# A change to a kernel

A Trainium2 kernel in raw Bass. Each change is traced through the code before it is run; then its result is given, and at the end why.

## The inputs

From the reference program:

~~~python
kernel_name = 'mk_vit_tower_cls_d1_tok_img768_r4_ffe6b0'
~~~

The reference program's inputs, by name, type and shape:

~~~text
x: float32 [8, 3, 128, 128]
cls_tok: float32 [1, 1, 192]
L0_tok_W: float32 [768, 192]
L0_tok_b: float32 [192]
L0_tok_positions: float32 [1, 192, 14, 14]
L0_tok_cls_embedding: float32 [1, 1, 192]
L0_attn_Wqr: float32 [192, 192]
L0_attn_Wqi: float32 [192, 192]
L0_attn_Wkr: float32 [192, 192]
L0_attn_Wki: float32 [192, 192]
L0_attn_Wv: float32 [192, 192]
L0_ffn_attn_q: float32 [4, 192, 768]
L0_ffn_attn_k: float32 [4, 192, 768]
L0_ffn_attn_v: float32 [4, 192, 768]
L0_ffn_attn_o: float32 [4, 768, 192]
L0_ffn_ffn_wi: float32 [4, 192, 768]
L0_ffn_ffn_wo: float32 [4, 768, 192]
L0_ffn_ln1: float32 [4, 192]
L0_ffn_ln2: float32 [4, 192]
L0_ffn_ln_f: float32 [192]
L0_ffn_rel_emb: float32 [32, 12]
L0_ffn_gate_w: float32 [2, 192, 8]
L0_ffn_moe_w1: float32 [2, 8, 192, 768]
L0_ffn_moe_w2: float32 [2, 8, 768, 192]
~~~

## The kernel

This version passes the check below. Parts that the changes do not touch are left out, as marked.

~~~python
from contextlib import ExitStack
import numpy as _np
import concourse.bass as bass
from concourse import mybir
ALU = mybir.AluOpType
ACT = mybir.ActivationFunctionType
AX_X = mybir.AxisListType.X
F32 = mybir.dt.float32
F32R = mybir.dt.float32r
BF16 = mybir.dt.bfloat16
U32 = mybir.dt.uint32
I32 = mybir.dt.int32
B, S = 8, 66
PATCHES = 64
D, TAIL = 192, 64
HALF_B = B // 2
NT = HALF_B * S
H, DK = 12, 64
HC, DC = 12, 16
F = 768
KT = F // 128
LAYERS, EXPERTS = 4, 8
MOE_LAYERS = (1, 3)
PATCH_K = 768 // 128
HG = H // 2
RT, RTN = 3, NT // 3
EPS_LN, EPS_RMS = 1e-5, 1e-6
WC = 3 * 2 * D
VEC_LOADS = 2 * 3
SMALL_LOADS = 3 + 3 * len(MOE_LAYERS) + 1
NVEC = 3 + 2 * LAYERS + 1
def blocks_of(layer):
    return 1 + (EXPERTS if layer in MOE_LAYERS else 0)
def stages():
    def y(hf, layer, blk):
        yield ("y_tail", hf, layer, blk)
        yield ("y_main", hf, layer, blk)
    def hid(hf, layer, blk):
        yield ("hid", hf, layer, blk, 0)
        yield ("hid", hf, layer, blk, 1)
    def o(hf, layer):
        yield ("o_tail", hf, layer)
        yield ("o_main", hf, layer)
    def split_block(layer, blk):
        yield ("split", None, "w1", layer, blk)
        yield ("split", None, "w2", layer, blk)
    def warm(n):
        yield ("warm", None, n)
    def qk(hf, layer):
        yield ("qk", hf, layer, 0)
        yield ("qk", hf, layer, 1)
    yield ("cls", 0)
# ... lines 53 to 116 left out
    for layer in range(LAYERS):
        last = blocks_of(layer) - 1
        if layer not in MOE_LAYERS:
# ... lines 120 to 175 left out
                    yield ("tp", 0, layer, b)
                if b == early == 0:
                    yield ("scores_end", 0, layer)
                yield ("scores", 1, layer, b)
                if b >= early:
                    yield ("pv", 0, layer, b)
                yield ("v", 1, layer, b)
            yield ("tp", 1, layer, 0)
            yield ("o_tail", 0, layer)
            yield ("pv", 1, layer, 0)
            yield ("tp", 1, layer, 1)
            yield ("scores_end", 1, layer)
            yield ("o_main", 0, layer)
            yield ("squares", 0, "ln2")
            yield from warm(1)
            yield ("pv", 1, layer, 1)
            yield ("tp", 1, layer, 2)
            yield ("norm", 0, "ln2", layer)
            yield ("pv", 1, layer, 2)
            yield ("tp", 1, layer, 3)
            yield from warm(3)
            yield ("scale", 0, "ln2", layer)
            yield ("pv", 1, layer, 3)
            yield from warm(6)
            yield from hid(0, layer, 0)
            yield ("split", None, "qkv", layer + 1, 0)
            yield from y(0, layer, 0)
            yield ("squares", 0, "ln1")
            yield ("o_tail", 1, layer)
            yield ("norm", 0, "ln1", layer + 1)
            yield ("split", None, "qkv", layer + 1, 1)
            yield from warm(4)
            yield ("scale", 0, "ln1", layer + 1)
            yield ("o_main", 1, layer)
            yield ("squares", 1, "ln2")
            continue
        yield ("qk", 0, layer, 0)
        yield ("norm", 1, "ln2", layer - 1)
        yield ("split", None, "qkv", layer, 2)
        yield ("qk", 0, layer, 1)
        yield ("scale", 1, "ln2", layer - 1)
        for b in range(HALF_B):
            yield ("scores", 0, layer, b)
            yield ("v", 0, layer, b)
            if b == 0:
                yield ("split", None, "o", layer, 0)
        yield from hid(1, layer - 1, 0)
        yield ("tp", 0, layer, 0)
        yield ("scores_end", 0, layer)
        yield ("y_tail", 1, layer - 1, 0)
        yield ("pv", 0, layer, 0)
        yield ("tp", 0, layer, 1)
        yield ("split", None, "w1", layer, 0)
        yield ("y_main", 1, layer - 1, 0)
        yield ("squares", 1, "ln1")
        yield from warm(2)
        yield ("pv", 0, layer, 1)
        yield ("tp", 0, layer, 2)
        yield ("norm", 1, "ln1", layer)
        yield from warm(2)
# ... lines 236 to 287 left out
        for blk in range(2, last + 1):
# ... lines 289 to 313 left out
class Tally:
    def __init__(self):
        self.n = 0
    def next(self):
        self.n += 1
        return self.n
def vit_tower(nc, patches, tok_w, pos, vecs, wcomplex, wvc, sign, onehot, rel_emb,
              attn_q, attn_k, attn_v, attn_o, ffn_wi, ffn_wo, gate_w, moe_w1, moe_w2, out):
    with ExitStack() as ctx:
        def sb(name, shape, dt=F32):
            return ctx.enter_context(nc.sbuf_tensor(name, shape, dt))
        def sem(name):
            return ctx.enter_context(nc.semaphore(name))
        hT = sb("hT", [128, 2, B * S])
        h1T = sb("h1T", [128, 2, B * S])
        wqkv = sb("wqkv", [128, 2, 3, 2, F], F32R)
        wo = sb("wo", [128, KT, 2 * D], F32R)
        w1_1 = sb("w1_1", [128, 2, 2, F], F32R)
        with nc.sbuf_tensor("rawcx", [128, 2, WC], F32) as rawcx:
# ... lines 333 to 336 left out
        xs = [sb(f"xs{i}", [128, 3, NT], F32R) for i in range(2)]
# ... lines 338 to 343 left out
        bias_rows = nc.dram_tensor("bias_rows", (H, 2 * S), F32, kind="Internal").ap()
        sq = sb("sq", [128, 2, NT])
# ... lines 346 to 351 left out
        mean_w = sb("mean_w", [128, 128])
        half_w = sb("half_w", [128, 128])
# ... lines 354 to 358 left out
        fold = sb("fold", [128, 128])
# ... lines 360 to 369 left out
        with nc.sbuf_tensor("cq_late", [128, 3, 3, NT], F32) as cq_late, \
                nc.sbuf_tensor("vc", [S, B, HC // 2, 3, DC], F32) as vc, \
                nc.sbuf_tensor("csq", [S, 2, 2, 3, 2 * S], F32) as csq, \
                nc.sbuf_tensor("probT_late", [S, 2, HG, S], F32) as probT_late:
# ... lines 374 to 377 left out
        CWB_AT = HALF_B * F
        def cwb_of(hf, e):
            at = hf * CWB_AT
            return cwb[:, at:at + NT * EXPERTS].rearrange("p (t e) -> p e t", e=EXPERTS)[:, e]
        cw_rows = nc.dram_tensor("cw_rows", (len(MOE_LAYERS), 2, NT, EXPERTS), F32, kind="Internal").ap()
# ... lines 383 to 395 left out
        def banks(name, n):
            return [ctx.enter_context(nc.psum_tensor(f"{name}{i}", [128, 512], F32)) for i in range(n)]
# ... lines 398 to 404 left out
        cx_hi, cx_split = sem("cx_hi"), sem("cx_split")
        chunk_hi = sem("chunk_hi")
        chunk_split = sem("chunk_split")
        pool_step, dve_step = sem("pool_step"), sem("dve_step")
        consts_ready = sem("consts_ready")
        a_full, a_free = sem("a_full"), sem("a_free")
        d_full, d_free = sem("d_full"), sem("d_free")
        s_full, s_free = sem("s_full"), sem("s_free")
        h1_ready = sem("h1_ready")
        sq_ready, rs_ready, x_ready = sem("sq_ready"), sem("rs_ready"), sem("x_ready")
        csq_free = sem("csq_free")
        sqrt_ready = sem("sqrt_ready")
        max_ready, sub_ready, exp_ready = sem("max_ready"), sem("sub_ready"), sem("exp_ready")
        rcp_ready, prob_ready = sem("rcp_ready"), sem("prob_ready")
        h_full, h_ready, h_free = sem("h_full"), sem("h_ready"), sem("h_free")
        cw_stored, cw_loaded = [sem("cw_stored0"), sem("cw_stored1")], [sem("cw_loaded0"), sem("cw_loaded1")]
        diff_ready, eg_ready, cw_ready = sem("diff_ready"), sem("eg_ready"), sem("cw_ready")
        out_ready, out_done = sem("out_ready"), sem("out_done")
        order = list(stages())
        chunks = [x[2:] for x in order if x[0] == "split"]
        FFN = [(layer, blk) for layer in range(LAYERS) for blk in range(blocks_of(layer))]
        def ffn_no(layer, blk):
            return FFN.index((layer, blk))
        def chunk_source(kind, layer, i):
            if kind == "qkv":
                return (attn_q, attn_k, attn_v)[i][layer]
            if kind == "o":
                return attn_o[layer]
            if i == 0:
                return (ffn_wi if kind == "w1" else ffn_wo)[layer]
            return (moe_w1 if kind == "w1" else moe_w2)[MOE_LAYERS.index(layer), i - 1]
        def rows_in(kind):
            return kind in ("qkv", "w1")
        def chunks_until(kind, layer, i):
            return chunks.index((kind, layer, i)) + 1
        A_GROUPS = {"cproj": 3, "cscores": 2, "ctp": 2, "qk": KT, "v": 2, "tp": 2}
        S_GROUPS = {"cscores": 2, "scores": 2}
        H_GROUPS = {"hid": KT // 2}
        D_GROUPS = {"emb": 1, "mean": 1, "bias": 1, "norm": 1, "scale": 1, "cvals": 1, "cpv": 1, "pv": 1,
                    "o_tail": 1, "o_main": 1, "fold": 1, "logits": 1, "y_tail": 1, "y_main": 1}
        def groups_after(table, stage):
            return sum(table.get(x[0], 0) for x in order[:order.index(stage) + 1])
        def x_ready_after(stage):
            return sum(x[0] == "scale" and x[2] in ("complex", "ln1", "ln2") for x in order[:order.index(stage) + 1])
        def roots_after(norm_stage):
            return sum(1 + (x[2] == "encoder") for x in order[:order.index(norm_stage) + 1] if x[0] == "norm")
        def bank_places():
            homes = {"a": pa, "s": ps, "h": [pa[0], ps[0], pa[1], ps[1], pa[2]]}
            freed = {"a": a_free, "s": s_free, "h": h_free}
            places, holder = {"a": [], "s": [], "h": []}, {}
            for x in order:
                for family, table in (("a", A_GROUPS), ("s", S_GROUPS), ("h", H_GROUPS)):
                    for _ in range(table.get(x[0], 0)):
                        n = len(places[family])
                        bank = homes[family][n % len(homes[family])]
                        places[family].append((bank, holder.get(id(bank))))
                        holder[id(bank)] = (freed[family], n + 1)
            return places
        places = bank_places()
        def hidden_after(y_stage, k):
            return groups_after(H_GROUPS, ("hid",) + y_stage[1:] + (1,)) - KT + k + 1
        def probs(u):
            return prob_late[:, u - HALF_B] if HALF_B <= u < B else prob[:, u % HALF_B]
        def chunk_places(c):
            kind, layer, i = chunks[c]
            slot = raw[:, c % 2, :]
            if rows_in(kind):
                w = wqkv[:, :, i] if kind == "qkv" else w1[ffn_no(layer, i) % 2]
                return slot.rearrange("p (a n) -> p a n", a=2), w[:, 0], w[:, 1]
            w = wo if kind == "o" else w2[ffn_no(layer, i) % 2]
            return slot[:, 0:KT * D].rearrange("p (k n) -> p k n", k=KT), w[:, :, 0:D], w[:, :, D:2 * D]
        block = ctx.enter_context(nc.Block())
        @block.sync
        def _(sp):
            sp.dma_start(tokw_sb[:, :, 0:D], tok_w.rearrange("(k p) n -> p k n", p=128)).then_inc(in_tok[0], 16)
            sp.dma_start(tokw_sb[:, :, D:256], tok_w.rearrange("(k p) n -> p k n", p=128)[:, :, 128:D]).then_inc(in_tok[0], 16)
            for hf in range(2):
                cols = slice(hf * HALF_B * PATCHES, (hf + 1) * HALF_B * PATCHES)
                sp.dma_start(patch_sb[:, :, cols], patches.rearrange("(k p) n -> p k n", p=128)[:, :, cols]).then_inc(in_tok[hf], 16)
            sp.dma_start(rawcx[:, 0, :], wcomplex[0:128]).then_inc(in_cx, 16)
            sp.dma_start(rawcx[0:TAIL, 1, :], wcomplex[128:D]).then_inc(in_cx, 16)
            sp.dma_start(rawcx[TAIL:128, 1, :], wcomplex[128:D]).then_inc(in_cx, 16)
            def load(c):
                kind, layer, i = chunks[c]
                src = chunk_source(kind, layer, i)
                slot = raw[:, c % 2, :]
                if rows_in(kind):
                    dst = slot.rearrange("p (a n) -> p a n", a=2)
                    sp.dma_start(dst[:, 0, :], src[0:128]).then_inc(raw_loaded[c % 2], 16)
                    sp.dma_start(dst[0:TAIL, 1, :], src[128:D]).then_inc(raw_loaded[c % 2], 16)
                    sp.dma_start(dst[TAIL:128, 1, :], src[128:D]).then_inc(raw_loaded[c % 2], 16)
                else:
                    sp.dma_start(slot[:, 0:KT * D].rearrange("p (k n) -> p k n", k=KT),
                                 src.rearrange("(k p) n -> p k n", p=128)).then_inc(raw_loaded[c % 2], 16)
            load(0)
            load(1)
            sp.wait_ge(d_free, groups_after(D_GROUPS, ("bias", 0)))
            sp.dma_start(bias_rows, bias_cols[:, :]).then_inc(bias_stored, 16)
            sp.wait_ge(bias_stored, 16)
            sp.dma_start(bias[:, :, :], bass.AP(bias_rows.tensor, 0, [[1, S], [2 * S, H], [1, S]])).then_inc(bias_loaded, 16)
            for c in range(2, len(chunks)):
                sp.wait_ge(chunk_split, c - 1)
                load(c)
            for hf in range(2):
                sp.wait_ge(out_ready, hf + 1)
                cols = slice(hf * NT, (hf + 1) * NT)
                sp.dma_start(out[0:128, cols], hT[:, 0, cols]).then_inc(out_done, 16)
                sp.dma_start(out[128:D, cols], hT[0:TAIL, 1, cols]).then_inc(out_done, 16)
            sp.wait_ge(out_done, 64)
        @block.gpsimd
        def _(pool):
            steps, chunk_no, subs, muls = Tally(), Tally(), Tally(), Tally()
            def diagonal(dst, base):
                return nc.gpsimd.affine_select(out=dst[:, :], in_=dst[:, :], compare_op=ALU.not_equal, fill=1.0,
                                               base=base, pattern=[[-1, 128]], channel_multiplier=1)
            def done(ins):
                ins.then_inc(pool_step, 1)
                pool.wait_ge(pool_step, steps.next())
            nc.gpsimd.memset(warm_w[:, :], 0.0)
            nc.gpsimd.memset(warm_x[:, :], 0.0)
# ... lines 525 to 531 left out
            done(diagonal(fold, TAIL))
            diagonal(fold, -TAIL).then_inc(consts_ready, 1)
            for e in range(EXPERTS):
                ins = nc.gpsimd.memset(iota[:, e:e + 1], float(e))
            ins.then_inc(consts_ready, 1)
            def low_parts():
# ... lines 538 to 547 left out
                for i, (whole, high, low) in enumerate(pieces):
                    ins = nc.gpsimd.tensor_tensor(low, whole, high.bitcast(F32), ALU.subtract)
                    if i + 1 < len(pieces):
                        done(ins)
                ins.then_inc(chunk_split, 1)
            def sub_max():
                u = subs.next() - 1
                p, m = probs(u), mx[:, u % B]
                pool.wait_ge(max_ready, u + 1)
                nc.gpsimd.tensor_tensor(p, p, m.unsqueeze(2).to_broadcast([S, H, S]), ALU.subtract).then_inc(sub_ready, 1)
            def scale_probs():
                u = muls.next() - 1
                p, r = probs(u), rc[:, u % B]
                pool.wait_ge(rcp_ready, u + 1)
                nc.gpsimd.tensor_tensor(p, p, r.unsqueeze(2).to_broadcast([S, H, S]), ALU.mult).then_inc(prob_ready, 1)
            def inverse_root(stage):
                pool.wait_ge(d_free, groups_after(D_GROUPS, stage))
                nc.gpsimd.tensor_tensor(rs[:, stage[1], :], var[:, :], exponent[:, :], ALU.pow).then_inc(rs_ready, 1)
                if stage[2] == "encoder":
                    nc.gpsimd.tensor_tensor(rs_enc[:, stage[1], :], var_enc[:, :], exponent[:, :], ALU.pow).then_inc(rs_ready, 1)
# ... lines 568 to 591 left out
        def _(pe):
            a_no, d_no, s_no, h_no, sq_no = (Tally() for _ in range(5))
            def next_bank(family, tally):
                bank, holder = places[family][tally.next() - 1]
                if holder:
                    pe.wait_ge(*holder)
                return bank
            def bank_a():
                return next_bank("a", a_no)
            def bank_s():
                return next_bank("s", s_no)
            def bank_h():
                return next_bank("h", h_no)
            def bank_d():
                g, n = d_no.next() - 1, len(pd)
                if g >= n:
                    pe.wait_ge(d_free, g - n + 1)
                return pd[g % n]
            def mm(out_ap, lhsT, rhs, first, last):
                return nc.tensor.matmul(out_ap, lhsT, rhs, start=first, stop=last)
            def product(out_ap, pairs, full):
                for n, (lhsT, rhs) in enumerate(pairs):
                    last = mm(out_ap, lhsT, rhs, n == 0, n == len(pairs) - 1)
                last.then_inc(full, 1)
            def split_pairs(w_hi, w_lo, x, cols):
                return [(w_hi[:, 0, cols], x[:, 0]), (w_hi[:, 0, cols], x[:, 1]), (w_lo[:, 0, cols], x[:, 0]),
                        (w_hi[:, 1, cols], x[:, 2]), (w_lo[:, 1, cols], x[:, 2])]
            def column_sums(src, full):
                product(bank_d()[:, 0:NT], [(mean_w[:, :], src[:, 0, :]), (half_w[:, :], src[:, 1, :])], full)
            def out_pairs(w, x, part):
                pairs = []
                for k in range(KT):
                    if part == "tail":
                        pairs += [(w[:, k, 128:256], x[:, 0, k]), (w[:, k, 128:256], x[:, 1, k])]
                    else:
                        pairs += [(w[:, k, 0:128], x[:, 0, k]), (w[:, k, 0:128], x[:, 1, k]), (w[:, k, 256:384], x[:, 0, k])]
                return pairs
            def half_cols(hf):
                return slice(hf * NT, (hf + 1) * NT)
            def transposes(u, g, bank, full):
                for j in range(HG):
                    last = nc.tensor.transpose(bank[0:S, j * S:(j + 1) * S], probs(u)[:, g * HG + j, :], ident[0:S, 0:S])
                last.then_inc(full, 1)
            pe.wait_ge(consts_ready, 2)
            for stage in order:
# ... lines 637 to 648 left out
                    g = d_no.n
                    if g >= len(pd):
                        pe.wait_ge(d_free, g - len(pd) + 1)
                    for _ in range(stage[2]):
                        mm(pd[g % len(pd)][:, :], warm_w[:, :], warm_x[:, :], True, True)
                elif name == "mean":
                    pe.wait_ge(d_free, groups_after(D_GROUPS, ("emb", hf, 1) if stage[2] == "tokens" else ("cpv", hf, HALF_B - 1)))
                    column_sums(hT[:, :, half_cols(hf)], d_full)
                elif name == "norm":
                    pe.wait_ge(sq_ready, sq_no.next())
                    bank = bank_d()
                    for r in range(RT):
                        cols = slice(r * RTN, (r + 1) * RTN)
                        mm(bank[0:RTN, r:r + 1], sq[:, 0, cols], mean_w[:, 0:1], True, False)
                        last = mm(bank[0:RTN, r:r + 1], sq[:, 1, cols], half_w[:, 0:1], False, True)
                    last.then_inc(d_full, 1)
                elif name == "scale":
                    kind, layer = stage[2:4]
                    both = kind == "encoder" or kind == "ln1" and layer == 0
                    pe.wait_ge(rs_ready, roots_after(("norm", hf, "encoder" if both else kind, layer)) - (both and kind == "ln1"))
                    root = rs_enc if kind == "encoder" else rs
                    bank = bank_d()
                    for r in range(RT):
                        last = mm(bank[:, r * RTN:(r + 1) * RTN], root[:, hf, r:r + 1].to_broadcast([RTN, 128]),
                                  ident[0:RTN, 0:RTN], True, True)
                    last.then_inc(d_full, 1)
                elif name == "cproj":
                    if stage[2] == 0:
                        pe.wait_ge(x_ready, x_ready_after(("scale", hf, "complex", 0)))
                        if hf == 0:
                            pe.wait_ge(cx_split, 1)
# ... lines 680 to 685 left out
                elif name == "cscores":
# ... lines 687 to 690 left out
                    for first, bank, full in ((0, bank_s, s_full), (2, bank_a, a_full)):
                        pair = [bank(), bank()]
                        for j in range(3):
                            for g in range(2):
                                row = slice(32 * (first + g), 32 * (first + g) + 32)
                                last = mm(pair[g][0:S, j * 2 * S:(j + 1) * 2 * S], cq[hf][row, 0, j, cols], cq[hf][row, 1:3, j, cols], True, True)
                                if j == 2:
                                    last.then_inc(full, 1)
                elif name == "ctp":
                    u = hf * HALF_B + stage[2]
# ... lines 701 to 703 left out
                elif name == "cpv":
# ... lines 705 to 707 left out
                    for a in range(2):
                        for odd in range(2):
                            for c in range(4):
                                q = 4 + c % 2 if a else c
                                h = 2 * q + odd
                                last = mm(bank[32 * c:32 * c + 32, a * S:(a + 1) * S], vc[:, u, q, odd:odd + 2, :],
                                          probTs[u % 2][:, h // HG, h % HG, :], odd == 0, odd == 1)
                    last.then_inc(d_full, 1)
                elif name == "qk":
                    layer, i = stage[2:4]
                    if i == 0:
                        pe.wait_ge(x_ready, x_ready_after(("scale", hf, "ln1", layer)))
                    pe.wait_ge(chunk_split, chunks_until("qkv", layer, i))
                    for m in range(KT):
                        product(bank_a()[:, 0:NT],
                                split_pairs(wqkv[:, 0, i], wqkv[:, 1, i], xs[hf], slice(m * 128, (m + 1) * 128)), a_full)
                elif name == "v":
                    b = stage[3]
                    pe.wait_ge(chunk_split, chunks_until("qkv", stage[2], 2))
                    for n in range(2):
                        cols = slice(n * F // 2, (n + 1) * F // 2)
                        tok = slice(b * S, (b + 1) * S)
                        pairs = split_pairs(wqkv[:, 0, 2], wqkv[:, 1, 2], xs[hf][:, :, tok], cols)
                        product(bank_a()[0:S, 0:F // 2], [(x, w) for w, x in pairs], a_full)
                elif name == "scores":
# ... lines 733 to 737 left out
                    for j in range(HG):
                        for g in range(2):
                            row = slice(DK * g, DK * g + DK)
                            last = mm(pair[g][0:S, j * S:(j + 1) * S], qk[row, 0, j, cols], qk[row, 1, j, cols], True, True)
                            if j == HG - 1:
                                last.then_inc(s_full, 1)
                elif name == "tp":
                    u = B * (stage[2] + 1) + hf * HALF_B + stage[3]
# ... lines 746 to 748 left out
                elif name == "pv":
# ... lines 750 to 753 left out
                    for g in range(2):
                        pe.wait_ge(a_free, groups_after(A_GROUPS, ("tp", hf, layer, b)) - 1 + g)
                        for h in range(g * HG, (g + 1) * HG):
                            at = DK * (h % 2)
                            last = mm(bank[at:at + DK, (h // 2) * S:(h // 2 + 1) * S], vtok[0:S, hf * HALF_B + b, h * DK:(h + 1) * DK],
                                      probT[:, g, h - g * HG, :], True, True)
                    last.then_inc(d_full, 1)
                elif name in ("o_tail", "o_main"):
                    layer = stage[2]
                    if name == "o_tail":
                        pe.wait_ge(chunk_split, chunks_until("o", layer, 0))
                        pe.wait_ge(d_free, groups_after(D_GROUPS, ("pv", hf, layer, HALF_B - 1)))
                    product(bank_d()[:, 0:NT], out_pairs(wo, wide[hf], name[2:]), d_full)
                elif name == "fold":
                    pe.wait_ge(d_free, groups_after(D_GROUPS, ("y_tail", hf, stage[2], EXPERTS)))
                    product(bank_d()[:, 0:NT], [(fold[:, :], cacc[:, hf, :])], d_full)
                elif name == "logits":
                    g = gate[:, MOE_LAYERS.index(stage[2])]
                    pe.wait_ge(x_ready, x_ready_after(("scale", hf, "ln2", stage[2])))
                    pe.wait_ge(small_ready, 2)
                    bank = bank_d()
                    for r in range(RT):
                        cols = slice(r * RTN, (r + 1) * RTN)
                        at = slice(r * EXPERTS, (r + 1) * EXPERTS)
                        mm(bank[0:RTN, at], xn[hf][:, 0, cols], g[:, 0, :], True, False)
                        last = mm(bank[0:RTN, at], xn[hf][:, 1, cols], g[:, 1, :], False, True)
                    last.then_inc(d_full, 1)
                elif name == "hid":
                    layer, blk, part = stage[2:5]
                    if blk == part == 0:
                        pe.wait_ge(x_ready, x_ready_after(("scale", hf, "ln2", layer)))
                    if part == 0:
                        pe.wait_ge(chunk_split, chunks_until("w1", layer, blk))
                    w = w1[ffn_no(layer, blk) % 2]
                    for m in range(part * KT // 2, (part + 1) * KT // 2):
                        product(bank_h()[:, 0:NT], split_pairs(w[:, 0], w[:, 1], xs[hf], slice(m * 128, (m + 1) * 128)), h_full)
                elif name in ("y_tail", "y_main"):
                    layer, blk = stage[2:4]
                    bank = bank_d()[:, 0:NT]
                    if name == "y_tail":
                        pe.wait_ge(chunk_split, chunks_until("w2", layer, blk))
                    pairs = out_pairs(w2[ffn_no(layer, blk) % 2], wide[hf], name[2:])
                    for n, (lhsT, rhs) in enumerate(pairs):
                        if name == "y_tail" and n % 2 == 0:
                            pe.wait_ge(h_free, hidden_after(stage, n // 2))
                        last = mm(bank, lhsT, rhs, n == 0, n == len(pairs) - 1)
                    last.then_inc(d_full, 1)
        @block.scalar
        def _(act):
            a_no, s_no, pair_no, subs, hid_no, diff_no, chunk_no = (Tally() for _ in range(7))
            loads = [0, 0]
            def bank_a():
                g = a_no.next() - 1
                act.wait_ge(a_full, g + 1)
                return places["a"][g][0]
            def copy_a(dst, sign=None):
                src = bank_a()[:, 0:NT]
                if sign is None:
                    nc.scalar.activation(dst, src, ACT.Copy).then_inc(a_free, 1)
                else:
                    nc.scalar.activation(dst, src, ACT.Identity, scale=sign).then_inc(a_free, 1)
            def copy_transposed(g):
                src = bank_a()[0:S, 0:HG * S].rearrange("p (h n) -> p h n", h=HG)
                nc.scalar.activation(probT[:, g], src, ACT.Copy).then_inc(a_free, 1)
            def exps():
                u = subs.next() - 1
                act.wait_ge(sub_ready, u + 1)
                nc.scalar.activation(probs(u), probs(u), ACT.Exp).then_inc(exp_ready, 1)
            def high_part():
# ... lines 823 to 826 left out
                if kind == "qkv" and layer:
                    act.wait_ge(a_full, groups_after(A_GROUPS, ("v", 1, layer - 1, HALF_B - 1)))
                elif kind == "o" and layer:
                    act.wait_ge(d_full, groups_after(D_GROUPS, ("o_main", 1, layer - 1)))
                elif kind in ("w1", "w2") and ffn_no(layer, i) == 1:
                    act.wait_ge(a_full, groups_after(A_GROUPS, ("cproj", 1, 2)))
                elif kind == "w1" and ffn_no(layer, i) >= 2:
                    act.wait_ge(h_full, groups_after(H_GROUPS, ("hid", 1) + FFN[ffn_no(layer, i) - 2] + (1,)))
                elif kind == "w2" and ffn_no(layer, i) >= 2:
                    act.wait_ge(d_full, groups_after(D_GROUPS, ("y_main", 1) + FFN[ffn_no(layer, i) - 2]))
                src, hi, lo = chunk_places(c)
                nc.scalar.activation(hi, src, ACT.Copy).then_inc(chunk_hi, 1)
            def squares(stage, at):
                hf, kind = stage[1:3]
                source = [x for x in order[:at] if x[0] in ("mean", "scale", "fold", "o_main", "y_main") and x[1] == hf][-1]
                before = [x for x in order[:at] if x[0] == "norm"]
                act.wait_ge(d_free, groups_after(D_GROUPS, source))
                if before:
                    act.wait_ge(d_full, groups_after(D_GROUPS, before[-1]))
                src = xn[hf][:, :, :] if kind in ("complex", "encoder") else hT[:, :, hf * NT:(hf + 1) * NT]
                nc.scalar.activation(sq[:, :, :], src, ACT.Square).then_inc(sq_ready, 1)
            act.dma_start(oneh_sb, onehot).then_inc(in_bias, 16)
            act.dma_start(rel_sb, rel_emb).then_inc(in_bias, 16)
            for dst, src, loaded in ((vec, vecs, in_vec), (posT, pos, in_vec), (wvc_sb, wvc, in_small)):
                act.dma_start(dst[:, 0, :], src[0:128]).then_inc(loaded, 16)
                act.dma_start(dst[0:TAIL, 1, :], src[128:D]).then_inc(loaded, 16)
                act.dma_start(dst[TAIL:128, 1, :], src[128:D]).then_inc(loaded, 16)
            act.dma_start(sgn[:, :], sign).then_inc(in_small, 16)
            for m in range(len(MOE_LAYERS)):
                act.dma_start(gate[:, m, 0, :], gate_w[m, 0:128]).then_inc(in_small, 16)
# ... lines 857 to 861 left out
            nc.scalar.activation(wcx[0], rawcx[:, :, :], ACT.Copy).then_inc(cx_hi, 1)
            act.wait_ge(in_small, 16 * SMALL_LOADS)
            nc.scalar.activation(wvc_sb[:, 1, :], wvc_sb[:, 1, :], ACT.Copy, scale=0.5).then_inc(small_ready, 1)
            nc.scalar.activation(gate[:, :, 1, :], gate[:, :, 1, :], ACT.Copy, scale=0.5).then_inc(small_ready, 1)
            for at, stage in enumerate(order):
                name, hf = stage[0:2]
                if name == "cproj":
                    for j in range(3):
                        copy_a(cq[hf][:, stage[2], j, :], sgn[:, 0:1] if stage[2] == 2 else None)
                elif name == "squares":
                    squares(stage, at)
                elif name == "sqrt_table":
                    nc.scalar.activation(gsc[0:1, 0, 0:1], mean_w[0:1, 0:1], ACT.Sqrt)
                elif name == "cscores":
                    for pair in range(2):
                        n = pair_no.next() - 1
                        if n >= 2:
                            act.wait_ge(csq_free, n - 1)
                        for g in range(2):
# ... lines 881 to 886 left out
                            nc.scalar.activation(csq[:, n % 2, g], bank[0:S, 0:6 * S].rearrange("p (j n) -> p j n", j=3),
                                                 ACT.Square).then_inc(free, 1)
                elif name == "croot":
                    u = hf * HALF_B + stage[2]
                    act.wait_ge(csq_free, 2 * (u + 1))
                    nc.scalar.activation(probs(u), probs(u), ACT.Sqrt, scale=1.0 / DC).then_inc(sqrt_ready, 1)
                elif name == "cexp":
                    exps()
# ... lines 895 to 901 left out
                elif name == "v":
                    layer, b = stage[2:4]
                    if b == 0 and layer - 1 in MOE_LAYERS:
                        act.wait_ge(d_free, groups_after(D_GROUPS, ("y_main", hf, layer - 1, EXPERTS)))
                    for n in range(2):
                        nc.scalar.activation(vtok[0:S, hf * HALF_B + b, n * F // 2:(n + 1) * F // 2], bank_a()[0:S, 0:F // 2],
# ... lines 908 to 916 left out
                elif name == "hid":
                    gate_fn = ACT.Gelu if stage[3] else ACT.Relu
                    for m in range(stage[4] * KT // 2, (stage[4] + 1) * KT // 2):
                        n = hid_no.next() - 1
                        bank = places["h"][n][0][:, 0:NT]
                        act.wait_ge(h_full, n + 1)
                        nc.scalar.activation(wide[hf][:, 0, m, :], bank, gate_fn)
                        nc.scalar.activation(bank, bank, gate_fn).then_inc(h_ready, 1)
                elif name == "logits":
                    act.wait_ge(diff_ready, diff_no.next())
                    nc.scalar.activation(gsc[:, :, 1:2], gsc[:, :, 0:1], ACT.Exp).then_inc(eg_ready, 1)
                elif name == "cw_out":
                    i = MOE_LAYERS.index(stage[2])
                    act.wait_ge(cw_ready, 2 * i + hf + 1)
                    act.dma_start(cw_rows[i, hf].rearrange("(r p) e -> p r e", r=RT), cw[:, hf, :, :]).then_inc(cw_stored[hf], 16)
                elif name == "cw_in":
                    i = MOE_LAYERS.index(stage[2])
                    act.wait_ge(cw_stored[hf], 16 * (i + 1))
                    row = cw_rows[i, hf].rearrange("t e -> (t e)").unsqueeze(0)
                    act.dma_start(cwb[:, hf * CWB_AT:hf * CWB_AT + NT * EXPERTS], row.to_broadcast([128, NT * EXPERTS])).then_inc(cw_loaded[hf], 16)
        @block.vector
        def _(dve):
            d_no, s_no, steps, maxes, sums = (Tally() for _ in range(5))
            hid_no, eg_no = (Tally() for _ in range(2))
            def done(ins):
                ins.then_inc(dve_step, 1)
                dve.wait_ge(dve_step, steps.next())
            def bank_d():
                g = d_no.next() - 1
                dve.wait_ge(d_full, g + 1)
                return pd[g % len(pd)]
            def bank_s():
                g = s_no.next() - 1
                dve.wait_ge(s_full, g + 1)
                return ps[g % 2]
            def half(t, hf):
                return t[:, :, hf * NT:(hf + 1) * NT]
            def max_of(u):
                nc.vector.tensor_reduce(mx[:, u % B], probs(u), AX_X, ALU.max).then_inc(max_ready, 1)
            def sum_of():
                u = sums.next() - 1
                dve.wait_ge(exp_ready, u + 1)
                done(nc.vector.tensor_reduce(rc[:, u % B], probs(u), AX_X, ALU.add))
                nc.vector.reciprocal(rc[:, u % B], rc[:, u % B]).then_inc(rcp_ready, 1)
            def split_x(hf, x):
                z = xs[hf]
                done(nc.vector.tensor_copy(z[:, 0:3:2, :], x[:, :, :]))
                nc.vector.tensor_tensor(z[:, 1, :], x[:, 0, :], z[:, 0, :].bitcast(F32), ALU.subtract)
                nc.vector.tensor_tensor(z[TAIL:128, 2, :], x[TAIL:128, 1, :], z[TAIL:128, 2, :].bitcast(F32),
                                        ALU.subtract).then_inc(x_ready, 1)
            def norm(stage):
                kind = stage[2]
                n = roots_after(stage) - 1 - (kind == "encoder")
                if n:
                    dve.wait_ge(rs_ready, n)
                sums = bank_d()[0:RTN, 0:RT]
                if kind == "encoder":
                    nc.vector.tensor_scalar(var_enc[:, :], sums, EPS_LN, None, ALU.add)
                    nc.vector.tensor_scalar(var[:, :], sums, 1.0 + EPS_RMS, EPS_RMS * EPS_LN, ALU.mult, ALU.add).then_inc(d_free, 1)
                else:
                    nc.vector.tensor_scalar(var[:, :], sums, EPS_LN if kind == "complex" else EPS_RMS, None, ALU.add).then_inc(d_free, 1)
            def scale(hf, kind, layer):
                h = half(hT, hf)
                bank = bank_d()
                if kind in ("complex", "encoder"):
                    r2 = bank[:, 0:NT].unsqueeze(1).to_broadcast([128, 2, NT])
                    dst = xn[hf][:, :, :] if kind == "complex" else h
                    if kind == "encoder":
                        dve.wait_ge(h1_ready, hf + 1)
                    nc.vector.tensor_tensor(dst, xn[hf][:, :, :], r2, ALU.mult).then_inc(d_free, 1)
                    dve.wait_ge(d_free, d_no.n)
                    if kind == "complex":
                        split_x(hf, xn[hf])
# ... lines 990 to 996 left out
                ins.then_inc(d_free, 1)
                dve.wait_ge(d_free, d_no.n)
                if kind == "final":
                    nc.vector.tensor_tensor(h, xn[hf][:, :, :], half(h1T, hf), ALU.add).then_inc(out_ready, 1)
                else:
                    split_x(hf, x)
            def router(hf):
                bank = bank_d()
                nc.vector.tensor_copy(lg[:, :, :], bank[0:RTN, 0:RT * EXPERTS].rearrange("p (r e) -> p r e", r=RT)).then_inc(d_free, 1)
                dve.wait_ge(d_free, d_no.n)
                for r in range(RT):
                    ins = nc.vector.max(top[:, r, :], lg[:, r, :])
# ... lines 1009 to 1013 left out
                done(nc.vector.tensor_copy(topf[:, :, :], topi[:, :, :]))
                dve.wait_ge(eg_ready, eg_no.next())
                done(nc.vector.tensor_scalar(gsc[:, :, 2:3], gsc[:, :, 1:2], 1.0, None, ALU.add))
                done(nc.vector.reciprocal(gsc[:, :, 3:4], gsc[:, :, 2:3]))
# ... lines 1018 to 1023 left out
            def add_part(bank, dst, weight, first):
                part = bank[:, 0:NT]
                if weight is not None:
                    done(nc.vector.tensor_tensor(part, part, weight, ALU.mult))
                if first:
                    ins = nc.vector.tensor_copy(dst, part)
                else:
                    ins = nc.vector.tensor_tensor(dst, part, dst, ALU.add)
                ins.then_inc(d_free, 1)
                dve.wait_ge(d_free, d_no.n)
            def add_tail(bank, hf):
                tail = half(hT, hf)[:, 1, :]
                rows = (slice(0, TAIL), slice(TAIL, 128))
                for term in rows:
                    for copy in rows:
                        ins = nc.vector.tensor_tensor(tail[copy], bank[term, 0:NT], tail[copy], ALU.add)
                    if term is rows[0]:
                        done(ins)
                ins.then_inc(d_free, 1)
                dve.wait_ge(d_free, d_no.n)
            for stage in order:
                name, hf = stage[0:2]
                if name == "cls":
                    dve.wait_ge(in_vec, 16 * VEC_LOADS)
                    dve.wait_ge(consts_ready, 2)
                    for a in range(2):
                        nc.vector.tensor_copy(hT[:, a, :].rearrange("p (b s) -> p b s", b=B)[:, :, 0:2],
# ... lines 1051 to 1060 left out
                elif name == "mean":
                    h = half(hT, hf)
                    dve.wait_ge(d_free, d_no.n)
                    bank = bank_d()
                    for a in range(2):
                        ins = nc.vector.scalar_tensor_tensor(out=xn[hf][:, a, :], in0=bank[:, 0:NT], scalar=-1.0, in1=h[:, a, :],
                                                             op0=ALU.mult, op1=ALU.add)
                    ins.then_inc(d_free, 1)
                    dve.wait_ge(d_free, d_no.n)
                elif name == "norm":
                    norm(stage)
                elif name == "scale":
                    scale(hf, *stage[2:])
                elif name == "cvals":
                    if hf == 0 and stage[2] == 0:
                        dve.wait_ge(consts_ready, 3)
                    nc.vector.tensor_copy(vc[:, hf * HALF_B + stage[2], :, 0:3:2, :],
                                          bank_d()[0:S, 0:D].rearrange("p (q x c) -> p q x c", q=HC // 2, x=2)).then_inc(d_free, 1)
                elif name == "cscores":
                    u = hf * HALF_B + stage[2]
                    heads = probs(u).rearrange("p (j g) n -> p g j n", g=4)
                    for pair in range(2):
                        if pair == 0:
                            dve.wait_ge(s_free, groups_after(S_GROUPS, stage))
                        else:
                            dve.wait_ge(a_free, groups_after(A_GROUPS, stage))
                        c = csq[:, pair]
                        nc.vector.tensor_tensor(heads[:, 2 * pair:2 * pair + 2], c[:, :, :, 0:S], c[:, :, :, S:2 * S],
                                                ALU.add).then_inc(csq_free, 1)
                    s_no.n += 2
                elif name == "croot":
                    u = maxes.next() - 1
                    dve.wait_ge(sqrt_ready, u + 1)
                    max_of(u)
                elif name == "cexp":
# ... lines 1096 to 1099 left out
                elif name == "scores":
                    b = stage[3]
                    u = maxes.next() - 1
                    if stage[2] or hf:
                        dve.wait_ge(a_full, groups_after(A_GROUPS, ("tp", 1 - hf, stage[2] - (1 - hf), b)))
                    if stage[2] == 0 and hf == 0 and b == 0:
                        dve.wait_ge(bias_loaded, 16)
                    for g in range(2):
                        heads = slice(g, H, 2)
                        nc.vector.tensor_tensor(prob[:, b, heads, :], bank_s()[0:S, 0:HG * S].rearrange("p (h n) -> p h n", h=HG),
                                                bias[:, heads, ::-1], ALU.add).then_inc(s_free, 1)
                    dve.wait_ge(s_free, s_no.n)
                    max_of(u)
                    if b:
# ... lines 1114 to 1127 left out
                elif name == "hid":
                    for m in range(stage[4] * KT // 2, (stage[4] + 1) * KT // 2):
                        n = hid_no.next() - 1
                        dve.wait_ge(h_ready, n + 1)
                        nc.vector.tensor_tensor(wide[hf][:, 1, m, :], places["h"][n][0][:, 0:NT],
                                                wide[hf][:, 0, m, :].bitcast(F32), ALU.subtract).then_inc(h_free, 1)
                elif name in ("y_tail", "y_main"):
                    layer, blk = stage[2:4]
                    weight = cwb_of(hf, blk - 1) if blk else None
                    if blk == 1 and name == "y_tail":
                        dve.wait_ge(cw_loaded[hf], 16 * (MOE_LAYERS.index(layer) + 1))
                    if name == "y_tail" and layer not in MOE_LAYERS:
                        add_tail(bank_d(), hf)
# ... lines 1141 to 1144 left out
_INS = ["patches", "tok_w", "pos", "vecs", "wcomplex", "wvc", "sign", "onehot", "rel_emb",
        "attn_q", "attn_k", "attn_v", "attn_o", "ffn_wi", "ffn_wo", "gate_w", "moe_w1", "moe_w2"]
def _relative_buckets():
    up = _np.array([n if n < 8 else 8 + sum(n >= edge for edge in (12, 16, 23, 32, 46, 64, 91)) for n in range(S)])
    return {d: (16 if d > 0 else 0) + int(up[abs(d)]) for d in range(1 - S, S)}
def kernel(**inputs):
# ... lines 1151 to 1179 left out
    for name in _INS:
        a = _np.ascontiguousarray(arrays[name])
        feed[f"in_{name}_dram"] = a
        args.append(nc.dram_tensor(f"in_{name}_dram", a.shape, mybir.dt.from_np(a.dtype), kind="ExternalInput").ap())
    args.append(nc.dram_tensor("out_dram", (D, B * S), mybir.dt.float32, kind="ExternalOutput").ap())
# ... lines 1185 to 1188 left out
~~~

## The check

Each version is built for the chip and then run in the instruction-level simulator with its race detector on. The run must end, and the outputs must be finite and agree with the reference within bounds. A version can fail by a data race, a semaphore race, a deadlock, NaN or inf, wrong values, a read of memory that it has not written, or a refusal by the build. The simulator fills memory that was never written with NaN and refuses most reads of bytes that still belong to an earlier tile.

## Change 1, to the kernel above

~~~diff
--- before.py
+++ after.py
@@ -40,6 +40,7 @@
         yield ("hid", hf, layer, blk, 1)
     def o(hf, layer):
         yield ("o_tail", hf, layer)
+        yield ("tail_squares", hf, "ln2")
         yield ("o_main", hf, layer)
     def split_block(layer, blk):
         yield ("split", None, "w1", layer, blk)
@@ -182,6 +183,7 @@
                 yield ("v", 1, layer, b)
             yield ("tp", 1, layer, 0)
             yield ("o_tail", 0, layer)
+            yield ("tail_squares", 0, "ln2")
             yield ("pv", 1, layer, 0)
             yield ("tp", 1, layer, 1)
             yield ("scores_end", 1, layer)
@@ -199,9 +201,12 @@
             yield from warm(6)
             yield from hid(0, layer, 0)
             yield ("split", None, "qkv", layer + 1, 0)
-            yield from y(0, layer, 0)
+            yield ("y_tail", 0, layer, 0)
+            yield ("tail_squares", 0, "ln1")
+            yield ("y_main", 0, layer, 0)
             yield ("squares", 0, "ln1")
             yield ("o_tail", 1, layer)
+            yield ("tail_squares", 1, "ln2")
             yield ("norm", 0, "ln1", layer + 1)
             yield ("split", None, "qkv", layer + 1, 1)
             yield from warm(4)
@@ -223,6 +228,7 @@
         yield ("tp", 0, layer, 0)
         yield ("scores_end", 0, layer)
         yield ("y_tail", 1, layer - 1, 0)
+        yield ("tail_squares", 1, "ln1")
         yield ("pv", 0, layer, 0)
         yield ("tp", 0, layer, 1)
         yield ("split", None, "w1", layer, 0)
@@ -411,6 +417,7 @@
         d_full, d_free = sem("d_full"), sem("d_free")
         s_full, s_free = sem("s_full"), sem("s_free")
         h1_ready = sem("h1_ready")
+        hi_ready = sem("hi_ready")
         sq_ready, rs_ready, x_ready = sem("sq_ready"), sem("rs_ready"), sem("x_ready")
         csq_free = sem("csq_free")
         sqrt_ready = sem("sqrt_ready")
@@ -616,6 +623,18 @@
             def split_pairs(w_hi, w_lo, x, cols):
                 return [(w_hi[:, 0, cols], x[:, 0]), (w_hi[:, 0, cols], x[:, 1]), (w_lo[:, 0, cols], x[:, 0]),
                         (w_hi[:, 1, cols], x[:, 2]), (w_lo[:, 1, cols], x[:, 2])]
+            def first_products(banks, w_hi, w_lo, hf, scale_stage, full):
+                n, x = x_ready_after(scale_stage), xs[hf]
+                tiles = [(bank, slice(m * 128, (m + 1) * 128)) for m, bank in enumerate(banks)]
+                pe.wait_ge(hi_ready, n)
+                for bank, cols in tiles:
+                    mm(bank, w_hi[:, 0, cols], x[:, 0], True, False)
+                    mm(bank, w_lo[:, 0, cols], x[:, 0], False, False)
+                pe.wait_ge(x_ready, n)
+                for bank, cols in tiles:
+                    mm(bank, w_hi[:, 0, cols], x[:, 1], False, False)
+                    mm(bank, w_hi[:, 1, cols], x[:, 2], False, False)
+                    mm(bank, w_lo[:, 1, cols], x[:, 2], False, True).then_inc(full, 1)
             def column_sums(src, full):
                 product(bank_d()[:, 0:NT], [(mean_w[:, :], src[:, 0, :]), (half_w[:, :], src[:, 1, :])], full)
             def out_pairs(w, x, part):
@@ -655,12 +674,12 @@
                     pe.wait_ge(d_free, groups_after(D_GROUPS, ("emb", hf, 1) if stage[2] == "tokens" else ("cpv", hf, HALF_B - 1)))
                     column_sums(hT[:, :, half_cols(hf)], d_full)
                 elif name == "norm":
-                    pe.wait_ge(sq_ready, sq_no.next())
+                    n = sq_no.next()
                     bank = bank_d()
-                    for r in range(RT):
-                        cols = slice(r * RTN, (r + 1) * RTN)
-                        mm(bank[0:RTN, r:r + 1], sq[:, 0, cols], mean_w[:, 0:1], True, False)
-                        last = mm(bank[0:RTN, r:r + 1], sq[:, 1, cols], half_w[:, 0:1], False, True)
+                    for a, w in ((1, half_w), (0, mean_w)):
+                        pe.wait_ge(sq_ready, 2 * n - a)
+                        for r in range(RT):
+                            last = mm(bank[0:RTN, r:r + 1], sq[:, a, r * RTN:(r + 1) * RTN], w[:, 0:1], a == 1 and r == 0, a == 0 and r == RT - 1)
                     last.then_inc(d_full, 1)
                 elif name == "scale":
                     kind, layer = stage[2:4]
@@ -715,10 +734,11 @@
                     last.then_inc(d_full, 1)
                 elif name == "qk":
                     layer, i = stage[2:4]
+                    pe.wait_ge(chunk_split, chunks_until("qkv", layer, i))
                     if i == 0:
-                        pe.wait_ge(x_ready, x_ready_after(("scale", hf, "ln1", layer)))
-                    pe.wait_ge(chunk_split, chunks_until("qkv", layer, i))
-                    for m in range(KT):
+                        first_products([bank_a()[:, 0:NT] for _ in range(3)], wqkv[:, 0, 0], wqkv[:, 1, 0], hf,
+                                       ("scale", hf, "ln1", layer), a_full)
+                    for m in range(0 if i else 3, KT):
                         product(bank_a()[:, 0:NT],
                                 split_pairs(wqkv[:, 0, i], wqkv[:, 1, i], xs[hf], slice(m * 128, (m + 1) * 128)), a_full)
                 elif name == "v":
@@ -780,11 +800,13 @@
                     last.then_inc(d_full, 1)
                 elif name == "hid":
                     layer, blk, part = stage[2:5]
-                    if blk == part == 0:
-                        pe.wait_ge(x_ready, x_ready_after(("scale", hf, "ln2", layer)))
                     if part == 0:
                         pe.wait_ge(chunk_split, chunks_until("w1", layer, blk))
                     w = w1[ffn_no(layer, blk) % 2]
+                    if blk == part == 0:
+                        first_products([bank_h()[:, 0:NT] for _ in range(KT // 2)], w[:, 0], w[:, 1], hf,
+                                       ("scale", hf, "ln2", layer), h_full)
+                        continue
                     for m in range(part * KT // 2, (part + 1) * KT // 2):
                         product(bank_h()[:, 0:NT], split_pairs(w[:, 0], w[:, 1], xs[hf], slice(m * 128, (m + 1) * 128)), h_full)
                 elif name in ("y_tail", "y_main"):
@@ -838,13 +860,18 @@
                 nc.scalar.activation(hi, src, ACT.Copy).then_inc(chunk_hi, 1)
             def squares(stage, at):
                 hf, kind = stage[1:3]
-                source = [x for x in order[:at] if x[0] in ("mean", "scale", "fold", "o_main", "y_main") and x[1] == hf][-1]
+                source = [x for x in order[:at] if x[0] in ("mean", "scale", "fold", "o_tail", "o_main", "y_tail", "y_main") and x[1] == hf][-1]
                 before = [x for x in order[:at] if x[0] == "norm"]
                 act.wait_ge(d_free, groups_after(D_GROUPS, source))
                 if before:
                     act.wait_ge(d_full, groups_after(D_GROUPS, before[-1]))
                 src = xn[hf][:, :, :] if kind in ("complex", "encoder") else hT[:, :, hf * NT:(hf + 1) * NT]
-                nc.scalar.activation(sq[:, :, :], src, ACT.Square).then_inc(sq_ready, 1)
+                if stage[0] == "tail_squares":
+                    nc.scalar.activation(sq[:, 1, :], src[:, 1, :], ACT.Square).then_inc(sq_ready, 1)
+                elif [x[0] for x in order[:at] if x[0] in ("squares", "tail_squares")][-1:] == ["tail_squares"]:
+                    nc.scalar.activation(sq[:, 0, :], src[:, 0, :], ACT.Square).then_inc(sq_ready, 1)
+                else:
+                    nc.scalar.activation(sq[:, :, :], src, ACT.Square).then_inc(sq_ready, 2)
             act.dma_start(oneh_sb, onehot).then_inc(in_bias, 16)
             act.dma_start(rel_sb, rel_emb).then_inc(in_bias, 16)
             for dst, src, loaded in ((vec, vecs, in_vec), (posT, pos, in_vec), (wvc_sb, wvc, in_small)):
@@ -868,7 +895,7 @@
                 if name == "cproj":
                     for j in range(3):
                         copy_a(cq[hf][:, stage[2], j, :], sgn[:, 0:1] if stage[2] == 2 else None)
-                elif name == "squares":
+                elif name in ("squares", "tail_squares"):
                     squares(stage, at)
                 elif name == "sqrt_table":
                     nc.scalar.activation(gsc[0:1, 0, 0:1], mean_w[0:1, 0:1], ACT.Sqrt)
@@ -937,7 +964,7 @@
         @block.vector
         def _(dve):
             d_no, s_no, steps, maxes, sums = (Tally() for _ in range(5))
-            hid_no, eg_no = (Tally() for _ in range(2))
+            hid_no, eg_no, splits = (Tally() for _ in range(3))
             def done(ins):
                 ins.then_inc(dve_step, 1)
                 dve.wait_ge(dve_step, steps.next())
@@ -960,7 +987,8 @@
                 nc.vector.reciprocal(rc[:, u % B], rc[:, u % B]).then_inc(rcp_ready, 1)
             def split_x(hf, x):
                 z = xs[hf]
-                done(nc.vector.tensor_copy(z[:, 0:3:2, :], x[:, :, :]))
+                nc.vector.tensor_copy(z[:, 0:3:2, :], x[:, :, :]).then_inc(hi_ready, 1)
+                dve.wait_ge(hi_ready, splits.next())
                 nc.vector.tensor_tensor(z[:, 1, :], x[:, 0, :], z[:, 0, :].bitcast(F32), ALU.subtract)
                 nc.vector.tensor_tensor(z[TAIL:128, 2, :], x[TAIL:128, 1, :], z[TAIL:128, 2, :].bitcast(F32),
                                         ALU.subtract).then_inc(x_ready, 1)
~~~

### Trace

1. Hunks in order.
- `o()` gains `tail_squares` between `o_tail` and `o_main`.
- The non-MoE layer body gains `("tail_squares", 0, "ln2")` after `o_tail 0`, `("tail_squares", 0, "ln1")` between `y_tail 0` and `y_main 0`, and `("tail_squares", 1, "ln2")` after `o_tail 1`.
- The following layer gains `("tail_squares", 1, "ln1")` after `y_tail 1`.
- New semaphore `hi_ready`.
- New `first_products`: three PSUM banks, reads of `xs[hf]`, waits on `hi_ready` and `x_ready`.
- `norm` on PE: two waits on `sq_ready`, plane 1 before plane 0, one start flag and one stop flag for the bank.
- `qk` and `hid` use `first_products` for their first three groups.
- `squares` on ScalarE writes plane 1, plane 0 or both of `sq`, raising `sq_ready` by 1, 1 or 2.
- `split_x` raises `hi_ready` and waits on it through `splits`.

2. `o()`, checked for counts. `tail_squares` is in no group table, so `groups_after` is unchanged. `order.index` still finds each named stage. The callers of `o()` are in left-out lines, so the order around them is not judged.

3. Does `sq_ready` count correctly? Norm n waits for `2 * n - 1` and then `2 * n`. A full squares raises it by 2; a tail followed by a main raises it by 1 and 1. For the first norm a full squares gives 2, which covers the waits for 1 and 2. In the printed non-MoE stages, `tail_squares 0 ln2` is followed by `squares 0 ln2` with no other squares stage between them, so the `[-1:] == ["tail_squares"]` test picks the half form. For `squares 0 ln1`, the previous squares-type stage is `tail_squares 0 ln1`, again the half form. For `squares 1 ln2`, it is `tail_squares 1 ln2`. Only ScalarE raises this semaphore, so the printed counts agree.

4. Is the new PSUM flag pattern in `norm` right? RTN = 264/3 = 88, so each output covers partitions 0 to 87, in quadrants 0 to 2.
- a=1, r=0 has start True: it clears the bits of that bank in those quadrants and writes column 0.
- a=1, r=1 and r=2 have start False, find their bits clear and overwrite.
- a=0, r=0, 1, 2 find the bits set and add. The last one has stop True.
The Trainium skill's PSUM page allows a single `first_mm` for groups in disjoint columns of one bank, which is this pattern. No warm stage can fall inside it, since the six matmuls belong to one stage. The values are right provided `sq` holds them.

5. Who protects `sq` from being overwritten? It is one buffer for both halves: `sq = sb("sq", [128, 2, NT])`. The guard is
`before = [x for x in order[:at] if x[0] == "norm"]` with `act.wait_ge(d_full, groups_after(D_GROUPS, before[-1]))`.
It waits for the last norm earlier in the order. It is enough only if every earlier squares has had its norm before the new writer. The placements are taken one by one.
- `tail_squares 0 ln2` after `o_tail 0`: the preceding squares-type stage for this layer is in left-out lines or in the previous layer, so it is not judged.
- `tail_squares 0 ln1` after `y_tail 0`: the last squares was `squares 0 ln2`, and `norm 0 ln2` lies between. Guarded.
- `tail_squares 1 ln2`: the order after the change is
`tail_squares 0 ln1`, `y_main 0`, `squares 0 ln1`, `o_tail 1`, `tail_squares 1 ln2`, `norm 0 ln1`.
Here the norm that consumes half 0's squares stands after the new writer. `before[-1]` is `("norm", 0, "ln2", layer)`, the older one.

6. That place is followed with layer 0. ScalarE writes `sq[:, 1, :]` for half 0 in `tail_squares 0 ln1`, raising `sq_ready` to 2n-1, and `sq[:, 0, :]` in `squares 0 ln1`, raising it to 2n. ScalarE next reaches `tail_squares 1 ln2`. Its source is `o_tail 1`, so it waits for `d_free` to reach the group of `o_tail 1` and for `d_full` to reach the group of `norm 0 ln2`, long since met. It then issues
`nc.scalar.activation(sq[:, 1, :], src[:, 1, :], ACT.Square).then_inc(sq_ready, 1)`.
PE, after the `o_tail 1` product, goes to `norm 0 ln1`. Its waits for `2 * n - 1` and `2 * n` are already met, and it reads `sq[:, 1, r * RTN:(r + 1) * RTN]` for r = 0, 1, 2.

7. Does another edge order the read before that write? The write waits for VectorE to free the `o_tail 1` group. VectorE needs only the `d_full` increment on the last `o_tail 1` matmul, which precedes the norm's matmuls in PE order. Nothing in that chain depends on a norm matmul. `bank_d()` in the norm may wait on an older `d_free`, which can only delay the reader. The norm's own `d_full` increment is awaited by VectorE's `norm 0 ln1`, later than its `o_tail 1` work. So the PE reads and the ScalarE write are unordered in either direction. Before the change `squares 1 ln2` stood after `norm 0 ln1` in the order, and its wait on `before[-1]` covered exactly this. If the write lands first, half 0's norm takes half 1's tail squares. This recurs for each layer through that body.

8. `tail_squares 1 ln1` in the next layer: `norm 1 ln2` of layer-1 precedes it, and `squares 1 ln1` and `norm 1 ln1` follow. No unread squares is outstanding among the printed stages. That placement closes.

9. Can the three banks of `first_products` deadlock? `bank_h` walks `pa[0], ps[0], pa[1], ps[1], pa[2]`, so three consecutive entries are distinct. `bank_a` has at least three banks, since `pa[2]` exists. All holders are earlier groups, never ones of this batch. Each bank gets its own start, and the later matmuls in it accumulate. No cycle.

10. Is `hi_ready` reached and sufficient? Each `split_x` raises `hi_ready` once and `x_ready` once, so n serves both. Between the two waits PE reads only `x[:, 0]`, finished by the copy. Planes 1 and 2, which VectorE still changes (`z[:, 1, :]` and `z[TAIL:128, 2, :]`), are read after `pe.wait_ge(x_ready, n)`. VectorE's wait on `splits.next()` replaces `done` one for one. The part of `scale` left out is unchanged.

11. Could a hang come first? `tail_squares` waits only on groups of earlier stages, and PE and VectorE reach those without the new result. No cycle appears.

12. Weighing: flags, counts, banks and `hi_ready` hold. The one fault is the unordered pair on `sq[:, 1, :]`, ScalarE's `tail_squares 1 ln2` against PE's `norm 0 ln1`. It lacks an order on every schedule, first in layer 0, and precedes any comparison of values. The race detector is expected to report a data race.

Verdict before the run: it fails with a data race (chance of passing: 4 in 100).

### Result

The version failed with a data race.

~~~text
RaceCondition: Single-core race (core 0)
WRITE(sq) without proper synchronization with prior op READ(sq) which is PE instruction #1167, but this WRITE is only synchronized with PE instructions through #1166.
Prior Instruction I-2372 :  PE Matmult wait:S[sq_ready]>=11 out=[dt.float32@pd2_set:[[512, 88], [1, 1]]] in=[dt.float32@half_w_set:[[128, 128], [1, 1]], dt.float32@sq_set+264:[[528, 128], [1, 88]]] start_tensor_calc=True stop_tensor_calc=False tile_size=(128, 128) tile_position=(0, 0) 
Current Instruction I-8152 : ACT Activation wait:S[d_full]>=44 out=[dt.float32@sq_set+264:[[528, 128], [1, 264]]] in=[dt.float32@hT_set+792:[[1056, 128], [1, 264]], 0, 1, 0] func=ActivationFunctionType.Square  update:S[sq_ready]++1
~~~

## Trying a fix

Steps 5 to 7 found this fault. The READ, PE #1167, waits for `sq_ready` 11, which is `2 * n - 1` for n = 6, and reads plane 1 at `sq_set+264`. The unordered WRITE is the tail-only `ACT` Square whose `d_full` wait of 44 reaches only PE #1166. It must follow that norm.

~~~diff
--- before.py
+++ after.py
@@ -207,6 +207,6 @@
             yield ("squares", 0, "ln1")
             yield ("o_tail", 1, layer)
+            yield ("norm", 0, "ln1", layer + 1)
             yield ("tail_squares", 1, "ln2")
-            yield ("norm", 0, "ln1", layer + 1)
             yield ("split", None, "qkv", layer + 1, 1)
             yield from warm(4)
~~~

With the norm first, `before[-1]` is `norm 0 ln1`, so its `d_full` increment orders all six reads before the write. The source stays `o_tail 1`, the next squares stage is still `squares 1 ln2`, and the counts stay 2 per norm. That norm needs only earlier squares, so no cycle arises. The remaining risk is the left-out callers of `o()`, where the added stage may likewise stand before an unread norm. Chance of passing: 84 in 100.

The patched version passed the check.

The run confirms the reorder cures the fault; the patched version was not run on a chip. It gives up placing half 1's tail squares ahead of `norm 0 ln1`, yet keeps them before `o_main 1`. The sentence on #1166 before the patch is wrong about the wait of 44: `before[-1]` puts that `d_full` wait on `norm 0 ln2`; the `d_free` wait after `o_tail 1` likely reaches #1166. The moved norm does not need only earlier squares: it also needs a bank, through `pe.wait_ge(d_free, g - n + 1)`, but that names an older group, so it closes no cycle.

## Why change 1 failed

Before the change, the wait on `before[-1]` named the norm that reads the old squares, and its `d_full` increment covered every read. The rule comes from the message and the Trainium skill's architecture overview: engines run in parallel, and unsynchronised access to the same memory is a real hazard. A chip is exposed too: half 0's norm could take half 1's squares. Whether timing would show it is not run.

The trace in hindsight. The forecast before the run was right. Steps 5 to 7 decided it and hold: the guard names an older norm, and no edge passes the `o_tail 1` product. Steps 2 and 5 left the callers of `o()` and the stage before `tail_squares 0 ln2` unjudged because those lines are left out. The patched version keeps `first_products`, `hi_ready` and the one-start norm and passes, which settles those doubts for the simulator only.

To carry over. When a stage that writes a shared single buffer is moved or split in an order list, and its guard is derived from the last reader earlier in that list, check that the reader of the previous contents still stands before the new writer, or that another wait orders its reads before the write.
